# A change to a kernel

A Trainium2 kernel in raw Bass. Each change is traced through the code before it is run; then its result is given, and at the end why.

## The inputs

The reference program's inputs, by name, type and shape:

~~~text
L0_attn_x: float32 [4, 512, 128]
L0_attn_qkv_w: float32 [384, 128]
L0_attn_proj_w: float32 [128, 128]
L0_attn_proj_b: float32 [128]
L0_attn_slopes: float32 [16]
L0_ffn_w1_w: float32 [512, 128]
L0_ffn_w1_s: float32 [512]
L0_ffn_w2_w: float32 [512, 128]
L0_ffn_w2_s: float32 [512]
L0_ffn_h1_w: float32 [512, 512]
L0_ffn_h1_s: float32 [512]
L0_ffn_h2_w: float32 [512, 512]
L0_ffn_h2_s: float32 [512]
L0_ffn_w3_w: float32 [128, 512]
L0_ffn_w3_s: float32 [128]
L1_attn_ln_w: float32 [128]
L1_attn_ln_b: float32 [128]
L1_attn_proj_W: float32 [128, 128]
L1_attn_proj_b: float32 [128]
L1_attn_fconv_W: float32 [128, 128]
L1_attn_fconv_b: float32 [128]
L1_attn_bconv_W: float32 [128, 128]
L1_attn_bconv_b: float32 [128]
L1_attn_deltaBC_W: float32 [96, 128]
L1_attn_dt_W: float32 [128, 64]
L1_attn_dt_b: float32 [128]
L1_attn_A_log: float32 [128, 16]
L1_attn_D: float32 [128]
L1_ffn_w_router: float32 [8, 128]
L1_ffn_w_gate: float32 [256, 128]
L1_ffn_w_down: float32 [8, 128, 256]
L2_attn_Mq: float32 [128, 512]
L2_attn_Mk: float32 [128, 512]
L2_attn_Mv: float32 [128, 128]
L2_ffn_r1_w: float32 [64, 134]
L2_ffn_r1_b: float32 [64]
L2_ffn_r2_w: float32 [32, 64]
L2_ffn_w_up: float32 [32, 512, 128]
L2_ffn_w_down: float32 [32, 128, 256]
L2_ffn_a_up: float32 [16, 256, 128]
L2_ffn_a_down: float32 [16, 128, 128]
L3_attn_w_q: float32 [128, 128]
L3_attn_w_k: float32 [128, 128]
L3_attn_w_v: float32 [128, 128]
L3_attn_w_o: float32 [128, 128]
L3_ffn_gate_weight: float32 [8, 128]
L3_ffn_W1: float32 [8, 128, 512]
L3_ffn_b1: float32 [8, 512]
L3_ffn_W2: float32 [8, 512, 128]
L3_ffn_b2: float32 [8, 128]
L3_ffn_Ws1: float32 [128, 512]
L3_ffn_bs1: float32 [512]
L3_ffn_Ws2: float32 [512, 128]
L3_ffn_bs2: float32 [128]
~~~

## The kernel

This version passes the check below. Parts that the changes do not touch are left out, as marked.

~~~python
import concourse.bass as bass
from concourse import mybir
from contextlib import ExitStack
import numpy as np
F32 = mybir.dt.float32
BF16 = mybir.dt.bfloat16
I32 = mybir.dt.int32
U32 = mybir.dt.uint32
ALU = mybir.AluOpType
ACT = mybir.ActivationFunctionType
AX = mybir.AxisListType
B = 4
N = 512
T = B * N
C = 128
# ... lines 16 to 19 left out
def cols(i, size=N):
    return bass.ds(i * size, size)
def spread(ap, size):
    return ap.unsqueeze(2).to_broadcast([ap.shape[0], ap.shape[1], size])
class Core:
# ... lines 25 to 29 left out
    def sb(self, ctx, name, shape, dt=F32):
        return ctx.enter_context(self.nc.sbuf_tensor(name, shape, dt))
    def ps(self, ctx, name, shape, dt=F32):
        return ctx.enter_context(self.nc.psum_tensor(name, shape, dt))
    def sem(self, name, software_dma=False):
        ctx = self.ctx if self.stage_ctx is None else self.stage_ctx
# ... lines 36 to 40 left out
    def flag(self, name):
        return self.sem(name, software_dma=True)
# ... lines 43 to 59 left out
def layernorm_stage(core, xT, tag, out=None, prefetch=None, wide_range=False):
    out = xT if out is None else out
# ... lines 62 to 126 left out
HD = C // HEADS
# ... lines 128 to 132 left out
STACK = HD * SLICES
GROUP = 4
# ... lines 135 to 141 left out
LEAST_AT = 96
PAIRS_OF_TILES = QT - 1
LOWER_ROWS = LEAST_ROWS + 9 * PAIRS_OF_TILES
HALF_AT = 64
# ... lines 146 to 149 left out
RING_BANKS = 3
# ... lines 151 to 157 left out
def attention_stage(core, A, xT, tag, alibi, first):
    nc = core.nc
    with ExitStack() as mem:
# ... lines 161 to 166 left out
        def load_weights(sp):
            sp.dma_start(M["wqkv"][:, :, :], A[f"{tag}_wqkv"]).then_inc(M["w_loaded"], 16)
            sp.dma_start(M["rope"][:, :, :], A[f"{tag}_rope"]).then_inc(M["w_loaded"], 16)
            if not first:
# ... lines 171 to 174 left out
        if not first:
            layernorm_stage(core, xT, f"{tag}_ln", prefetch=load_weights)
        attend(core, A, xT, tag, M, alibi, (load_weights, load_out_weights) if first else None)
def attend(core, A, xT, tag, M, alibi, loads):
# ... lines 179 to 183 left out
    def flag(name):
        return core.flag(f"{tag}_{name}")
# ... lines 186 to 238 left out
    for x in range(TOTAL):
        if 0 <= x - LAG < ATT_STEPS:
            uses += [("turned", x - LAG, 0), ("turned", x - LAG, 1)]
# ... lines 242 to 252 left out
    with ExitStack() as mem:
# ... lines 254 to 285 left out
        t_ps = core.ps(mem, f"{tag}_t_ps", [P, RING_BANKS, N])
# ... lines 287 to 291 left out
        def bank(*use):
            return t_ps[:, use_of[use] % RING_BANKS, :]
# ... lines 294 to 304 left out
        def _(sp):
# ... lines 306 to 326 left out
            def place(k):
# ... lines 328 to 331 left out
                for r in range(LEAST_ROWS):
                    if alibi:
                        rows = stack[LEAST_AT + r:LEAST_AT + r + 1, 0, g * GROUP:(g + 1) * GROUP, :]
                    else:
                        rows = stack[STACK + r:HALF_AT + STACK + r + 1:HALF_AT, 0, 2 * g:2 * g + 2, :]
                    sp.dma_start(rows.rearrange("e h (t p) -> e (h t) p", p=P),
# ... lines 338 to 391 left out
        def _(pe):
            def free_bank(*use):
# ... lines 394 to 397 left out
                if kind == "turned":
# ... lines 399 to 435 left out
            def turned(y, e):
# ... lines 437 to 439 left out
                out = bank("turned", y, e)
# ... lines 441 to 447 left out
                free_bank("turned", y, e)
# ... lines 449 to 508 left out
            for x in range(TOTAL):
# ... lines 510 to 516 left out
                if 0 <= y < ATT_STEPS:
                    turned(y, 0)
                if alibi and x < ATT_STEPS:
                    score(x, 1)
                if 0 <= y < ATT_STEPS:
                    turned(y, 1)
# ... lines 523 to 527 left out
        def _(act):
            def copy_high(i):
                wait(act, rotated, i + 1)
                wait(act, stored, 16 * 6 * i)
                nc.scalar.activation(parts[:, :, 0, :], prod[:, :, 0, :], ACT.Copy).then_inc(high, 1)
            def copy_middle(i):
                wait(act, rest, i + 1)
                nc.scalar.activation(parts[:, :, 1, :], prod[:, :, 0, :], ACT.Copy).then_inc(middle, 1)
            def keep_v(i):
# ... lines 537 to 541 left out
                nc.scalar.activation(vpad[:, i % 2, :, :, 0:HD],
                                     bank("between", i - 1, VALUES_AT).rearrange("p (t h d) -> p t h d", t=KT, h=HEADS),
                                     ACT.Copy).then_inc(v_kept, 1)
            def make_bias(h):
                nc.scalar.activation(bias[:, h, :], window[:, :], ACT.Copy,
                                     scale=slopes[:, h:h + 1]).then_inc(bias_ready, 1)
            def make_alibi(h):
                below = slice(LEAST_AT, LEAST_AT + LOWER_ROWS)
                wait(act, factors_ready, 2)
                for a in range(2):
                    nc.scalar.activation(stack[below, a, h, :], pattern[below, a, :], ACT.Copy,
                                         scale=factor[below, a, h:h + 1]).then_inc(alibi_ready, 1)
            def keep_least(k, src):
                wait(act, least_turned_ps, k + 1)
                wait(act, least_split, k - 1)
                nc.scalar.activation(least_turned[:, k % 2, :], src[0:U, 0:P], ACT.Copy).then_inc(turned_kept, 1)
            def exps(y, e):
# ... lines 559 to 561 left out
                nc.scalar.activation(probs[:, y % PROB_RING, e, :], bank("turned", y, e), ACT.Exp,
                                     scale=-1.0).then_inc(probs_ready, 1)
            def keep_values(k):
                wait(act, values_turned, k - 1)
                wait(act, sums_ready, KT * (k + 1))
                nc.scalar.activation(values[:, k % 2, :], o_ps[:, :], ACT.Copy).then_inc(values_kept, 1)
# ... lines 568 to 583 left out
            for x in range(TOTAL):
# ... lines 585 to 610 left out
                if i > 0 and s == HEADS_AT + 1:
                    wait(act, heads_turned, i)
                    nc.scalar.activation(headsT[:, :], bank("between", i, HEADS_AT), ACT.Copy).then_inc(headsT_kept, 1)
        @block.vector
        def _(dve):
# ... lines 616 to 630 left out
            def least_of(x):
# ... lines 632 to 648 left out
                else:
                    wait(dve, scores_ready, x + 1)
                    both = slice(unit(0, u), unit(1, u) + 1, GROUP_STEPS)
                    nc.vector.tensor_reduce(least[:, k % 2, both], s_ps[:, 2 * (x % 2):2 * (x % 2) + 2, :], axis=AX.X,
                                            op=ALU.min).then_inc(least_ready, 1)
            def normalise(k, src):
# ... lines 655 to 661 left out
                mine = heads[:, :, g * GROUP * HD:(g + 1) * GROUP * HD].rearrange("p t (h d) -> p t h d", d=HD)
# ... lines 663 to 665 left out
                nc.vector.tensor_tensor(mine, sums[:, :, :, 0:HD], weights, ALU.mult).then_inc(normalised, 1)
# ... lines 667 to 718 left out
        def _(pool):
# ... lines 720 to 748 left out
            if alibi:
# ... lines 750 to 752 left out
                for g in range(GROUPS):
                    mine = slice(g * GROUP, (g + 1) * GROUP)
                    nc.gpsimd.tensor_tensor(slopes_diag[:, :, mine, :],
                                            core.ident[:, :].unsqueeze(1).unsqueeze(1).to_broadcast(shape),
                                            slope_parts[:, :, mine].unsqueeze(3).to_broadcast(shape),
# ... lines 758 to 769 left out
def gated_mlp_stage(core, A, xT):
# ... lines 771 to 782 left out
    with ExitStack() as mem:
# ... lines 784 to 803 left out
        def _(pe):
# ... lines 805 to 817 left out
            def first(i):
# ... lines 819 to 832 left out
            with pe.Fori(0, B - 1) as i:
                first(i)
                up(i + 1)
                second_and_out(i)
            first(B - 1)
# ... lines 838 to 887 left out
DT_RANK = 64
BC = 2 * STATES
# ... lines 890 to 896 left out
def ssm_stage(core, A, xT):
    nc = core.nc
    with ExitStack() as mem:
        sb = lambda name, shape, dt=F32: core.sb(mem, f"s_{name}", shape, dt)
# ... lines 901 to 1011 left out
        def _(pe):
            def prepare(j, s):
# ... lines 1014 to 1035 left out
                if s in (10, 11):
                    r = s - 10
                    rows = slice(r * DT_RANK, (r + 1) * DT_RANK)
                    wait(pe, rank_ready, j + 1)
                    wait(pe, terms_ready, 4 * j + 2 + r)
                    nc.tensor.matmul(prep[:, :], wdt[rows, :], rank[rows, :], start=True,
# ... lines 1042 to 1097 left out
        def _(act):
            def prepare(j, s):
# ... lines 1100 to 1148 left out
                if s == 17:
                    wait(act, added_up, j - 1)
                    nc.scalar.activation(doubled[:, j % 2, :], xT[:, cols(j)], ACT.Copy, scale=2.0).then_inc(doubled_ready, 1)
                if s == 9:
                    wait(act, rank_ps_ready, j + 1)
                    nc.scalar.activation(rank[:, :], prep[:, :], ACT.Copy).then_inc(rank_ready, 1)
                if s in (12, 13, 14):
# ... lines 1156 to 1158 left out
                    nc.scalar.activation(parts[:, n, :], prep[0:BRANCHES * BC, :], ACT.Copy).then_inc(part_ready, 1)
            def keep_b(p):
                wait(act, b_ready, p + 1)
                wait(act, input_ready, p - B_RING + 1)
                nc.scalar.activation(bs[:, p % B_RING, :, :], b_ps[:, :, :], ACT.Copy).then_inc(b_kept, 1)
# ... lines 1164 to 1295 left out
def moe_route(core, xT, wr, tri, ones, iota, loaded, combine):
    nc = core.nc
    E = EXPERTS
# ... lines 1299 to 1304 left out
    with ExitStack() as mem:
# ... lines 1306 to 1335 left out
        def _(dve):
# ... lines 1337 to 1343 left out
            then(nc.vector.tensor_reduce(most[:, :], logits_ps[:, :, :], axis=AX.X, op=ALU.max))
# ... lines 1345 to 1347 left out
            then(nc.vector.tensor_reduce(total[:, :], gates[:, :, :], axis=AX.X, op=ALU.add))
# ... lines 1349 to 1371 left out
            then(nc.vector.tensor_reduce(total[:, :], gates[:, :, :], axis=AX.X, op=ALU.add))
# ... lines 1373 to 1375 left out
def moe_experts(core, xT, wg, wd, loaded, combine):
    nc = core.nc
    E = EXPERTS
# ... lines 1379 to 1385 left out
    turned = core.sem("m_turned")
    added = core.sem("m_added")
    with ExitStack() as mem:
# ... lines 1389 to 1393 left out
        t_ps = core.ps(mem, "m_t_ps", [P, N])
        block = mem.enter_context(core.block())
        @block.tensor
        def _(pe):
            pe.wait_ge(loaded, START + 32)
            with pe.Fori(0, B) as i:
# ... lines 1400 to 1404 left out
                for t in range(NT + 1):
# ... lines 1406 to 1416 left out
                    if t > 0:
                        pe.wait_ge(step, START + (i * NT + t) * E)
                        nc.tensor.transpose(t_ps[:, (t - 1) * P:t * P], mixed[:, (t - 1) % 2, :],
                                            core.ident[:, :]).then_inc(turned, 1)
# ... lines 1421 to 1428 left out
        def _(dve):
            with dve.Fori(0, B) as i:
                nc.vector.tensor_copy(weight[:, :, :], combine[:, bass.ds(i * NT, NT), :]).then_inc(combined, 1)
                dve.wait_ge(combined, START + i + 1)
                for t in range(NT):
                    dve.wait_ge(y_ready, START + NT * i + t + 1)
                    dve.wait_ge(turned, START + NT * i + max(t - 1, 0))
# ... lines 1436 to 1445 left out
                dve.wait_ge(turned, START + NT * (i + 1))
                nc.vector.tensor_tensor(xT[:, cols(i)], t_ps[:, :], xT[:, cols(i)], ALU.add).then_inc(added, 1)
QH = 8
QK = 64
# ... lines 1450 to 1459 left out
def query_softmax_stage(core, A, xT):
# ... lines 1461 to 1482 left out
    with ExitStack() as mem:
# ... lines 1484 to 1521 left out
        def _(pe):
# ... lines 1523 to 1548 left out
            def scores(g):
# ... lines 1550 to 1557 left out
                for e in range(2):
                    rows = slice(e * QK, (e + 1) * QK)
                    last = nc.tensor.matmul(banks[:, e, :], k[rows, i % 2, h, 2 * t:2 * t + 2, :],
                                            q[rows, i % 2, :, tok], start=True, stop=True)
# ... lines 1562 to 1586 left out
        def _(act):
            def prepare(j, s):
# ... lines 1589 to 1594 left out
                if s == 4 + PROJS:
                    wait(act, v_ps_ready, j + 1)
                    nc.scalar.activation(v[:, j % 2, :, :, :],
                                         p_ps[:, :].rearrange("p (h u d) -> p u h d", h=QH, u=Q_UNITS),
                                         ACT.Copy).then_inc(v_kept, 1)
# ... lines 1600 to 1617 left out
                if s == 1:
                    wait(pool, centred_ready, j + 1)
                    nc.gpsimd.tensor_tensor(square[:, :], centred[:, :], centred[:, :],
                                            ALU.mult).then_inc(square_ready, 1)
            def scale(d):
                wait(pool, v_kept, d // QH + 1)
                wait(pool, inverse_ready, d + 1)
                wait(pool, out_ready, d - 1)
                nc.gpsimd.tensor_tensor(
                    vs[:, d % 2, :, :, :], v[:, d // QH % 2, :, :, :],
                    inverse[:, d, :].unsqueeze(2).unsqueeze(3).to_broadcast([P, Q_UNITS, QH, VD]),
                    ALU.mult).then_inc(scaled_ready, 1)
            for s in range(Q_SLOTS):
                prepare(0, s)
            for g in range(Q_GROUPS):
                d, t = divmod(g, Q_PAIRS)
                if t == 1 and d > 0:
                    scale(d - 1)
                if g // Q_SLOTS + 1 < B:
                    prepare(g // Q_SLOTS + 1, g % Q_SLOTS)
            scale(Q_HEADS - 1)
        @block.vector
        def _(dve):
            def keep(j, n):
                wait(dve, proj_ready, PROJS * j + n + 1)
                a, b = divmod(n, Q_UNITS)
                if a == 0:
                    nc.vector.tensor_scalar(q[:, j % 2, b, :], proj_bank(j, n), QK ** -0.5, None,
                                            ALU.mult).then_inc(proj_kept, 1)
                else:
                    nc.vector.tensor_copy(k[:, j % 2, :, b, :],
                                          proj_bank(j, n).rearrange("p (h t) -> p h t", h=QH)).then_inc(proj_kept, 1)
            def prepare(j, s):
                if s == 0:
                    wait(dve, mean_ready, j + 1)
                    nc.vector.tensor_tensor(centred[:, :], xT[:, cols(j)], p_ps[:, :],
                                            ALU.subtract).then_inc(centred_ready, 1)
                if s == 3:
                    wait(dve, rstd_ready, j + 1)
                    nc.vector.tensor_tensor(xT[:, cols(j)], centred[:, :], rstd[:, :],
                                            ALU.mult).then_inc(normed_ready, 1)
                if 4 <= s < 4 + PROJS:
                    keep(j, s - 4)
            def invert(d):
                wait(dve, probs_ready, Q_UNITS * (d + 1))
                nc.vector.reciprocal(inverse[:, d, :], sums[:, d, :]).then_inc(inverse_ready, 1)
            def add(n):
                wait(dve, out_ready, Q_HALF * (n + 1))
                x = xT[:, cols(n, Q_HALF * HTOK)].rearrange("p (h t) -> p h t", h=Q_HALF)
                nc.vector.scalar_tensor_tensor(out=x, in0=o_ps[:, :, 0, :], scalar=mask[:, 0:1], in1=x,
                                               op0=ALU.mult, op1=ALU.add).then_inc(even_added, 1)
                wait(dve, even_added, n + 1)
                nc.vector.scalar_tensor_tensor(out=x, in0=o_ps[:, :, 1, :], scalar=mask[:, 1:2], in1=x,
                                               op0=ALU.mult, op1=ALU.add).then_inc(added, 1)
            for s in range(Q_SLOTS):
                prepare(0, s)
            wait(dve, loaded, 48)
            for g in range(Q_GROUPS):
                i, s = divmod(g, Q_SLOTS)
                d, t = divmod(g, Q_PAIRS)
                wait(dve, scores_ready, g + 1)
                nc.vector.tensor_reduce(most[:, g, :], score_banks(g), axis=AX.X, op=ALU.max,
                                        negate=True).then_inc(most_ready, 1)
                if t == 1 and d > 0:
                    invert(d - 1)
                if t == 0 and d > Q_HALF + 1 and d % Q_HALF == 2:
                    add(d // Q_HALF - 1)
                if i + 1 < B:
                    prepare(i + 1, s)
            invert(Q_HEADS - 1)
            add(Q_HEADS // Q_HALF - 1)
X_EXPERTS = 32
X_CAP = T * 5 // (4 * X_EXPERTS)
X_GROUPS = 16
X_INTER = 256
X_ROUTER = C // 2
PART_ROWS = 32
STAT_ROWS = 3 * PART_ROWS
ADAPTER_SCALE = 0.05
TAKEN = -2.0
# ... lines 1698 to 1704 stand in the diff
    rows_dram = nc.dram_tensor("x_rows", (T, X_ROW), F32).ap()
    results_dram = nc.dram_tensor("x_results", (2 * T, C), F32).ap()
    w_loaded = core.flag("x_w_loaded")
    r_loaded = core.flag("x_r_loaded")
    rows_stored = core.flag("x_rows_stored")
    results_zeroed = core.flag("x_results_zeroed")
    with ExitStack() as mem:
        wu = core.sb(mem, "x_wu", [C, X_EXPERTS, 2 * X_INTER])
        wd = core.sb(mem, "x_wd", [P, X_EXPERTS, X_INTER // P, C])
        wau = core.sb(mem, "x_wau", [C, X_GROUPS, 2 * P])
        wad = core.sb(mem, "x_wad", [P, X_GROUPS, C])
        iota = core.sb(mem, "x_iota", [P, TT, X_EXPERTS])
        fetch_at = core.sb(mem, "x_fetch_at", [X_CAP, X_EXPERTS], I32)
        gone = core.sb(mem, "x_gone", [X_CAP, X_EXPERTS])
        with ExitStack() as routing:
            r1x = core.sb(routing, "x_r1x", [C, X_ROUTER])
            r1s = core.sb(routing, "x_r1s", [STAT_ROWS, X_ROUTER])
            pick = core.sb(routing, "x_pick", [C, 4, 2])
            r1b = core.sb(routing, "x_r1b", [X_ROUTER, 1])
            r2 = core.sb(routing, "x_r2", [X_ROUTER, X_EXPERTS])
            chunk = core.sb(routing, "x_chunk", [P, 1])
            xt = core.sb(routing, "x_xt", [P, TT, X_ROW])
            hT = core.sb(routing, "x_hT", [X_ROUTER, T])
            def load_weights(sp):
                for dst, name in ((r1x[:, :], "x_r1x"), (r1s[:, :], "x_r1s"), (r1b[:, :], "x_r1b"),
                                  (pick[:, :, :], "x_pick"), (r2[:, :], "x_r2"), (iota[:, :, :], "x_iota"),
                                  (chunk[:, :], "x_chunk")):
                    sp.dma_start(dst, A[name]).then_inc(r_loaded, 16)
                for dst, name in ((wu[:, :, :], "x_wu"), (wau[:, :, :], "x_wau"), (wd[:, :, :, :], "x_wd"),
                                  (wad[:, :, :], "x_wad")):
                    half = dst.shape[1] // 2
                    for n in range(2):
                        sp.dma_start(dst[:, n * half:(n + 1) * half], A[name][:, n * half:(n + 1) * half]) \
                            .then_inc(w_loaded, 16)
            layernorm_stage(core, xT, "x_ln", prefetch=load_weights)
            sparse_stats(core, xT, r1x, r1s, r1b, pick, r_loaded, xt, hT)
            sparse_route(core, A, xt, hT, r2, iota, chunk, r_loaded, fetch_at, gone, rows_dram, results_dram,
                         rows_stored, results_zeroed)
        sparse_experts(core, xT, rows_dram, results_dram, wu, wd, wau, wad, iota, fetch_at, gone,
                       w_loaded, rows_stored, results_zeroed)
def sparse_stats(core, xT, r1x, r1s, r1b, pick, loaded, xt, hT):
    nc = core.nc
    turned = core.sem("x_turned")
    kept = core.sem("x_kept")
    mean_ready = core.sem("x_mean")
    centred_ready = core.sem("x_centred")
    squares_ready = core.sem("x_squares")
    sizes_ready = core.sem("x_sizes_ready")
    small_ready = core.sem("x_small")
    sums_ready = core.sem("x_sums_ready")
    ends_ready = core.sem("x_ends")
    ends_turned = core.sem("x_ends_turned")
    cleared = core.sem("x_stats_cleared")
    stats_kept = core.sem("x_stats_kept")
    hidden_ready = core.sem("x_hidden")
    with ExitStack() as mem:
        statsT = core.sb(mem, "x_statsT", [STAT_ROWS, T])
        centred = core.sb(mem, "x_xc", [C, T])
        squares = core.sb(mem, "x_sq", [C, 2, T])
        sizes = core.sb(mem, "x_sizes", [C, T])
        small = core.sb(mem, "x_small_sb", [C, T])
        ends = core.sb(mem, "x_ends_sb", [P, TT, 2])
        a_ps = core.ps(mem, "x_a_ps", [P, T])
        b_ps = core.ps(mem, "x_b_ps", [P, T])
        block = mem.enter_context(core.block())
        ENDS, ROOTS, MEANS = (slice(n * PART_ROWS, n * PART_ROWS + 2) for n in range(3))
        @block.tensor
        def _(pe):
            for i in range(B):
                nc.tensor.matmul(b_ps[:, cols(i)], core.avg[:, :], xT[:, cols(i)], start=True,
                                 stop=True).then_inc(mean_ready, 1)
            for t in range(TT):
                nc.tensor.transpose(a_ps[:, t * P:(t + 1) * P], xT[:, t * P:(t + 1) * P],
                                    core.ident[:, :]).then_inc(turned, 1)
            pe.wait_ge(loaded, 16 * 7)
            pe.wait_ge(centred_ready, START + B)
            for rows, first, second, ready, value in (
                    (MEANS, (0, xT[:, :]), (1, small[:, :]), small_ready, 1),
                    (ROOTS, (2, squares[:, 1, :]), (3, squares[:, 0, :]), squares_ready, 2)):
                pe.wait_ge(ready, START + value)
                for i in range(B):
                    for (n, src), start in ((first, True), (second, False)):
                        last = nc.tensor.matmul(b_ps[rows, cols(i)], pick[:, n, :], src[:, cols(i)],
# ... lines 1788 to 1800 left out
        def _(act):
            nc.scalar.activation(sizes[:, :], xT[:, :], ACT.Abs).then_inc(sizes_ready, 1)
            nc.scalar.activation(squares[:, 1, :], xT[:, :], ACT.Square).then_inc(squares_ready, 1)
            for i in range(B):
                act.wait_ge(turned, START + (TT // B) * (i + 1))
                nc.scalar.activation(xt[:, 4 * i:4 * i + 4, 0:C], a_ps[:, cols(i)].rearrange("p (t c) -> p t c", c=C),
                                     ACT.Copy).then_inc(kept, 1)
# ... lines 1808 to 1811 left out
            nc.scalar.activation(statsT[MEANS, :], b_ps[MEANS, :], ACT.Copy).then_inc(stats_kept, 1)
# ... lines 1813 to 1821 left out
        def _(dve):
# ... lines 1823 to 1829 left out
            nc.vector.tensor_reduce(ends[:, :, 0], xt[:, :, 0:C], axis=AX.X, op=ALU.min)
            nc.vector.tensor_reduce(ends[:, :, 1], xt[:, :, 0:C], axis=AX.X, op=ALU.max).then_inc(ends_ready, 1)
# ... lines 1832 to 1834 left out
def sparse_route(core, A, xt, hT, r2, iota, chunk, loaded, fetch_at, gone, rows_dram, results_dram,
                 rows_stored, results_zeroed):
    nc = core.nc
    E, CAP, CH = X_EXPERTS, X_CAP, X_CHUNKS
# ... lines 1839 to 1849 left out
    with ExitStack() as mem:
# ... lines 1851 to 1863 left out
        listed = core.sb(mem, "x_listed", [P, 2, CAP])
        where = core.sb(mem, "x_where", [P, CAP], U32)
        wheref = core.sb(mem, "x_wheref", [P, CAP])
        merged = core.sb(mem, "x_merged", [E, 2, CH * CAP])
        left = core.sb(mem, "x_left", [E, CH * CAP])
        best = core.sb(mem, "x_best", [E, 8])
        lists = core.sb(mem, "x_lists_sb", [E, CAP])
        fetchf = core.sb(mem, "x_fetchf", [CAP, E])
# ... lines 1872 to 1876 left out
        def _(sp):
# ... lines 1878 to 1883 left out
            sp.dma_start(rows_dram.rearrange("(t p) c -> p t c", p=P), xt[:, :, :]).then_inc(rows_stored, 16)
# ... lines 1885 to 1887 left out
        def _(pe):
# ... lines 1889 to 1897 left out
            nc.tensor.transpose(lists_ps[0:CAP, 0:E], lists[:, :], core.ident[0:E, 0:E]).then_inc(lists_turned, 1)
# ... lines 1899 to 1901 left out
            nc.scalar.activation(probs[:, :, :], score[:, :, :], ACT.Exp).then_inc(exp_ready, 1)
        @block.gpsimd
        def _(pool):
            nc.gpsimd.memset(zero[:, :], 0.0).then_inc(zeroed, 1)
        @block.vector
        def _(dve):
            done = [0]
            def then(instruction):
                instruction.then_inc(step, 1)
                done[0] += 1
                dve.wait_ge(step, done[0])
            dve.wait_ge(loaded, 16 * 7)
            dve.wait_ge(logits_ready, 1)
            then(nc.vector.tensor_reduce(most[:, :], logits_ps[:, :, :], axis=AX.X, op=ALU.max))
            nc.vector.tensor_tensor(score[:, :, :], logits_ps[:, :, :], spread(most[:, :], E),
                                    ALU.subtract).then_inc(shifted_ready, 1)
            dve.wait_ge(exp_ready, 1)
            then(nc.vector.tensor_reduce(total[:, :], probs[:, :, :], axis=AX.X, op=ALU.add))
            then(nc.vector.reciprocal(total[:, :], total[:, :]))
            then(nc.vector.tensor_tensor(probs[:, :, :], probs[:, :, :], spread(total[:, :], E), ALU.mult))
            for t in range(TT):
                last = nc.vector.max(top[:, t, :], probs[:, t, :])
            then(last)
            for t in range(TT):
                last = nc.vector.max_index(index[:, t, :], top[:, t, :], probs[:, t, :])
            then(last)
            then(nc.vector.tensor_copy(indexf[:, :, :], index[:, :, :]))
            for k in range(2):
                last = nc.vector.tensor_tensor(hits[:, k, :, :], iota[:, :, :], spread(indexf[:, :, k], E),
                                               ALU.is_equal)
            then(last)
            then(nc.vector.tensor_tensor(mask[:, :, :], hits[:, 0, :, :], hits[:, 1, :, :], ALU.add))
            then(nc.vector.tensor_tensor(probs[:, :, :], probs[:, :, :], mask[:, :, :], ALU.mult))
            for c in range(CH):
                some = slice(c * TT // CH, (c + 1) * TT // CH)
                last = nc.vector.scalar_tensor_tensor(out=quarters[:, :, c * E:(c + 1) * E], in0=mask[:, some, :],
                                                      scalar=-1.0, in1=probs[:, some, :], op0=ALU.add, op1=ALU.add)
            last.then_inc(score_ready, 1)
            then(nc.vector.tensor_tensor(total[:, :], top[:, :, 0], top[:, :, 1], ALU.add))
            then(nc.vector.reciprocal(total[:, :], total[:, :]))
            for k in range(2):
                nc.vector.tensor_tensor(xt[:, :, X_WEIGHT + k], top[:, :, k], total[:, :], ALU.mult)
            nc.vector.tensor_copy(xt[:, :, X_FIRST], indexf[:, :, 0])
            dve.wait_ge(place_loaded, 16)
            nc.vector.tensor_copy(xt[:, :, X_PLACE], place[:, :]).then_inc(payload_ready, 1)
            dve.wait_ge(score_turned, 1)
            then(nc.vector.tensor_copy(work[:, :], turn_ps[:, :]))
            for n in range(CAP // 8):
                some = slice(8 * n, 8 * n + 8)
                then(nc.vector.max(listed[:, 0, some], work[:, :]))
                then(nc.vector.max_index(where[:, some], listed[:, 0, some], work[:, :]))
                if n + 1 < CAP // 8:
                    then(nc.vector.match_replace(work[:, :], listed[:, 0, some], work[:, :], TAKEN))
            then(nc.vector.tensor_copy(wheref[:, :], where[:, :]))
            then(nc.vector.tensor_scalar(listed[:, 1, :], wheref[:, :], chunk[:, 0:1], None, ALU.add))
            for c in range(CH):
                last = nc.vector.tensor_copy(merged[:, :, c * CAP:(c + 1) * CAP], listed[c * E:(c + 1) * E, :, :])
            then(last)
            for n in range(CAP // 8):
                before = merged[:, 0, :] if n == 0 else left[:, :]
                then(nc.vector.max(best[:, :], before))
                then(nc.vector.match_replace(left[:, :], best[:, :], before, TAKEN))
            then(nc.vector.tensor_scalar(left[:, :], left[:, :], TAKEN, None, ALU.is_equal))
            then(nc.vector.scalar_tensor_tensor(out=left[:, :], in0=merged[:, 0, :], scalar=0.0, in1=left[:, :],
                                                op0=ALU.is_ge, op1=ALU.mult))
            then(nc.vector.tensor_tensor(left[:, :], left[:, :], merged[:, 1, :], ALU.mult))
            for n in range(CAP // 8):
                some = slice(8 * n, 8 * n + 8)
                last = nc.vector.max(lists[:, some], left[:, :])
                if n + 1 < CAP // 8:
                    then(last)
                    then(nc.vector.match_replace(left[:, :], lists[:, some], left[:, :], TAKEN))
            last.then_inc(lists_ready, 1)
            dve.wait_ge(lists_turned, 1)
            then(nc.vector.tensor_scalar(fetchf[:, :], lists_ps[0:CAP, 0:E], -1.0, 0.0, ALU.add, ALU.max))
            nc.vector.tensor_copy(fetch_at[:, :], fetchf[:, :])
            nc.vector.tensor_scalar(gone[:, :], lists_ps[0:CAP, 0:E], 0.0, X_GONE, ALU.is_equal, ALU.mult)
def sparse_experts(core, xT, rows_dram, results_dram, wu, wd, wau, wad, iota, fetch_at, gone,
                   w_loaded, rows_stored, results_zeroed):
    nc = core.nc
# ... lines 1982 to 1991 stand in the diff
    silu_ready = core.flag("x_silu")
    act_ready = core.flag("x_act")
    down_ready = core.flag("x_down")
    place_step = core.flag("x_place_step")
    weighed = core.flag("x_weighed")
    placed = core.flag("x_placed")
    result_ready = core.flag("x_result")
    results_loaded = [core.flag(f"x_results_loaded{i}") for i in range(B)]
    mixed = core.flag("x_mixed")
# ... lines 2001 to 2011 stand in the diff
        put_at = core.sb(mem, "x_put_at", [CAP, E], I32)
        y = core.sb(mem, "x_y", [P, 2, TT, C])
        t_ps = [core.ps(mem, f"x_t_ps{n}", [P, N]) for n in range(2)]
        up_ps = [core.ps(mem, f"x_up_ps{n}", [P, N]) for n in range(3)]
        d_ps = [core.ps(mem, f"x_d_ps{n}", [P, N]) for n in range(2)]
        y_ps = up_ps + t_ps[:1]
        block = mem.enter_context(core.block())
        def units():
            for g in range(G):
                yield g, None
                for e in range(PAIR * g, PAIR * (g + 1)):
                    yield g, e
# ... lines 2024 to 2031 stand in the diff
                    .then_inc(results_loaded[i], 16)
# ... lines 2033 to 2059 stand in the diff
            def turn(g):
                if g >= 2:
# ... lines 2062 to 2069 stand in the diff
                g, e = UNITS_ALL[n]
                if e is None:
                    pe.wait_ge(kept, g + 1)
                if n >= 3:
                    pe.wait_ge(act_ready, n - 2)
                first, count = (0, PAIR) if e is None else (e % PAIR, 1)
                src = slotsT[:, g % 2, first * CAP:(first + count) * CAP]
                tiles = 2 if e is None else 2 * JT
                for m in range(tiles):
                    w = wau[:, g, m * P:(m + 1) * P] if e is None else wu[:, e, m * P:(m + 1) * P]
                    last = nc.tensor.matmul(up_ps[n % 3][:, m * count * CAP:(m + 1) * count * CAP], w, src,
                                            start=True, stop=True)
                last.then_inc(up_ready, 1)
            def down(n):
                g, e = UNITS_ALL[n]
                if e is None:
                    return
                pe.wait_ge(act_ready, n + 1)
                if e >= 2:
                    pe.wait_ge(result_ready, e - 1)
                here = n % (2 * UNITS_G)
                adapter = (n - 1 - e % PAIR) % (2 * UNITS_G)
                for j in range(JT):
                    nc.tensor.matmul(d_ps[e % 2][0:CAP, 0:C], hid[:, here, j * CAP:(j + 1) * CAP], wd[:, e, j, :],
                                     start=(j == 0), stop=False)
                nc.tensor.matmul(d_ps[e % 2][0:CAP, 0:C], hid[:, adapter, e % PAIR * CAP:(e % PAIR + 1) * CAP],
                                 wad[:, g, :], start=False, stop=True).then_inc(down_ready, 1)
            turn(0)
            pe.wait_ge(w_loaded, 16 * 8)
            for n in range(len(UNITS_ALL) + 1):
                if n < len(UNITS_ALL):
                    up(n)
                    g, e = UNITS_ALL[n]
                    if e is None and g + 1 < G:
                        turn(g + 1)
                if n:
                    down(n - 1)
            for i in range(B):
                pe.wait_ge(mixed, i + 1)
                for t in range(CT):
                    last = nc.tensor.transpose(y_ps[i][:, t * P:(t + 1) * P], y[:, 0, i * CT + t, :], core.ident[:, :])
                last.then_inc(mixed_turned, 1)
        @block.scalar
        def _(act):
            def result(n):
                g, e = UNITS_ALL[n]
                if e is None:
# ... lines 2117 to 2125 stand in the diff
                    act.wait_ge(up_ready, n + 1)
                    if n >= 2:
                        act.wait_ge(act_ready, n - 1)
                    nc.scalar.activation(silu[:, n % 2, :], up_ps[n % 3][:, 0:PAIR * CAP], ACT.Silu) \
                        .then_inc(silu_ready, 1)
                if n >= 2:
                    result(n - 2)
        @block.vector
        def _(dve):
            done = [0]
            def then(instruction):
                instruction.then_inc(place_step, 1)
                done[0] += 1
                dve.wait_ge(place_step, done[0])
            def keep(g):
                dve.wait_ge(turned, g + 1)
                if g >= 2:
                    dve.wait_ge(up_ready, UNITS_G * (g - 1))
# ... lines 2144 to 2153 stand in the diff
                nc.vector.tensor_tensor(weight[:, 1, mine], second[:, mine], rows[:, :, X_WEIGHT + 1], ALU.mult)
                then(nc.vector.scalar_tensor_tensor(out=placef[:, mine], in0=second[:, mine], scalar=float(T),
                                                    in1=rows[:, :, X_PLACE], op0=ALU.mult, op1=ALU.add))
                nc.vector.tensor_tensor(weight[:, 0, mine], weight[:, 0, mine], weight[:, 1, mine],
                                        ALU.add).then_inc(weighed, 1)
                then(nc.vector.tensor_tensor(placef[:, mine], placef[:, mine], gone[:, mine], ALU.add))
                nc.vector.tensor_copy(put_at[:, mine], placef[:, mine]).then_inc(placed, 1)
            keep(0)
            for n in range(len(UNITS_ALL)):
                g, e = UNITS_ALL[n]
                dve.wait_ge(silu_ready, n + 1)
                if n >= 2 * UNITS_G:
                    dve.wait_ge(down_ready, PAIR * (n // UNITS_G - 1))
                nc.vector.scalar_tensor_tensor(
                    out=hid[:, n % (2 * UNITS_G), :], in0=up_ps[n % 3][:, PAIR * CAP:2 * PAIR * CAP],
                    scalar=ADAPTER_SCALE if e is None else 1.0, in1=silu[:, n % 2, :], op0=ALU.mult,
                    op1=ALU.mult).then_inc(act_ready, 1)
                if e is None and g + 1 < G:
                    keep(g + 1)
                if e is not None and e % SOME == 0:
                    weigh(e // SOME)
            for i in range(B):
                dve.wait_ge(results_loaded[i], 16)
                mine = y[:, 0, i * CT:(i + 1) * CT, :]
                nc.vector.tensor_tensor(mine, mine, y[:, 1, i * CT:(i + 1) * CT, :], ALU.add).then_inc(mixed, 1)
                if i > 0:
                    dve.wait_ge(mixed_turned, i)
                    nc.vector.tensor_tensor(xT[:, cols(i - 1)], y_ps[i - 1][:, :], xT[:, cols(i - 1)], ALU.add)
            dve.wait_ge(mixed_turned, B)
            nc.vector.tensor_tensor(xT[:, cols(B - 1)], y_ps[B - 1][:, :], xT[:, cols(B - 1)], ALU.add)
CH_EXPERTS = 8
CH_HID = 512
CH_HT = CH_HID // P
CH_ALL = CH_EXPERTS + 1
CHOSEN = 2 * T
SEARCH_STEPS = 16
TRIES = 3
PART_AT = 32
GATE_ROWS = 3 * PART_AT
def choice_stage(core, A, xT):
    with ExitStack() as mem:
        M = {"gates": core.sb(mem, "c_gates", [GATE_ROWS, T]),
             "gates_b": core.sb(mem, "c_gates_b", [GATE_ROWS, T], BF16),
             "w1": core.sb(mem, "c_w1", [C, CH_ALL, CH_HID]),
             "w2": core.sb(mem, "c_w2", [P, CH_ALL, CH_HT, C]),
             "b1": core.sb(mem, "c_b1", [P, CH_ALL, CH_HT]),
             "bs2": core.sb(mem, "c_bs2", [C, 1]),
             "kept": core.sb(mem, "c_kept", [C, T])}
        wr = core.sb(mem, "c_wr", [C, CH_EXPERTS])
        tri = core.sb(mem, "c_tri", [P, P])
        ones = core.sb(mem, "c_ones", [P, P])
        ones_b = core.sb(mem, "c_ones_b", [P, P], BF16)
        bits = core.sb(mem, "c_bits", [P, SEARCH_STEPS, TRIES], I32)
        unit = core.sb(mem, "c_unit", [P, SEARCH_STEPS])
        w_loaded = core.sem("c_w_loaded")
        loaded = core.sem("c_loaded")
        shared_loaded = core.sem("c_shared_loaded")
        w1, w2, b1, bs2, E = M["w1"], M["w2"], M["b1"], M["bs2"], CH_EXPERTS
        def load_weights(sp):
            for dst, name in ((wr[:, :], "c_wr"), (tri[:, :], "tri"), (ones[:, :], "ones"),
                              (ones_b[:, :], "c_ones_b"), (bits[:, :, :], "c_bits"), (unit[:, :], "c_unit")):
                sp.dma_start(dst, A[name]).then_inc(loaded, 16)
            for dst, src in ((w1[:, E, :], A["c_w1"][:, E]), (w2[:, E, :, :], A["c_w2"][:, E]),
                             (b1[:, :, :], A["c_b1"]), (bs2[:, :], A["c_bs2"])):
                sp.dma_start(dst, src).then_inc(shared_loaded, 16)
            sp.dma_start(w1[:, 0:E, :], A["c_w1"][:, 0:E]).then_inc(w_loaded, 16)
            sp.dma_start(w2[:, 0:E, :, :], A["c_w2"][:, 0:E]).then_inc(w_loaded, 16)
        layernorm_stage(core, xT, "c_ln", prefetch=load_weights)
        choice_route(core, xT, M, wr, tri, ones, ones_b, bits, unit, loaded, shared_loaded)
        choice_experts(core, A, xT, M, w_loaded)
def choice_route(core, xT, M, wr, tri, ones, ones_b, bits, unit, loaded, shared_loaded):
    nc = core.nc
    E = CH_EXPERTS
    gates, gates_b, w1, w2, b1, bs2, kept = (M[n] for n in ("gates", "gates_b", "w1", "w2", "b1", "bs2", "kept"))
    logits_ready = core.sem("c_logits")
    shifted_ready = core.sem("c_shifted")
    exp_ready = core.sem("c_exp")
    count_ready = core.sem("c_count")
    total_ready = core.sem("c_total")
    equal_ready = core.sem("c_equal")
    places_ready = core.sem("c_places")
    padded = core.sem("c_padded")
    gate_ready = core.sem("c_gate")
    gate_turned = core.sem("c_gate_turned")
    gates_copied = core.sem("c_gates_copied")
    step = core.sem("c_step")
    tried = core.sem("c_tried")
    passed = core.sem("c_passed")
    grown = core.sem("c_grown")
    threshold_ready = core.sem("c_threshold")
    up_ready = core.sem("c_shared_up")
    gelu_ready = core.sem("c_shared_gelu")
    down_ready = core.sem("c_shared_down")
    y_copied = core.sem("c_shared_copied")
    with ExitStack() as mem:
        most = core.sb(mem, "c_most", [P, TT])
        shifted = core.sb(mem, "c_shifted_sb", [P, TT, E])
        scores = core.sb(mem, "c_scores", [P, TT, E])
        total = core.sb(mem, "c_total_sb", [P, TT])
        above = core.sb(mem, "c_above", [P, TT, E])
        equal = core.sb(mem, "c_equal_sb", [P, TT, E])
        scratch = core.sb(mem, "c_scratch", [P, TRIES, TT * E])
        threshold = core.sb(mem, "c_threshold_sb", [P, 1], I32)
# ... lines 2257 to 2263 left out
        before = core.sb(mem, "c_before", [P, E])
# ... lines 2265 to 2323 left out
        def _(act):
            def copy_y(i):
                act.wait_ge(down_ready, START + CH_HT * (i + 1))
                nc.scalar.activation(kept[:, cols(i)], y_ps[:, :], ACT.Copy).then_inc(y_copied, 1)
# ... lines 2328 to 2342 left out
            for i in range(B):
                act.wait_ge(gates_copied, START + i + 1)
                nc.scalar.activation(gates_b[:, cols(i)], gates[:, cols(i)], ACT.Copy)
# ... lines 2346 to 2352 left out
        def _(dve):
# ... lines 2354 to 2360 left out
            then(nc.vector.tensor_reduce(most[:, :], logits_ps[:, :, :], axis=AX.X, op=ALU.max))
# ... lines 2362 to 2365 left out
            then(nc.vector.tensor_reduce(total[:, :], scores[:, :, :], axis=AX.X, op=ALU.add))
# ... lines 2367 to 2369 left out
            with dve.Fori(0, SEARCH_STEPS) as i:
                dve.wait_ge(threshold_ready, START + i + 1)
                nc.vector.tensor_tensor(trial[:, :], threshold[:, 0:1].to_broadcast([P, TRIES]),
                                        bits[:, bass.ds(i, 1), :].rearrange("p i n -> p (i n)"),
# ... lines 2374 to 2383 left out
                nc.vector.tensor_scalar(growth[:, :], enough[:, :], unit[:, bass.ds(i, 1)], None,
# ... lines 2385 to 2425 left out
    E = CH_EXPERTS
# ... lines 2427 to 2552 left out
def lay_ssm(I):
# ... lines 2554 to 2562 left out
    rows = np.arange(3 * BC)[:, None, None] % BC == np.arange(BC)[None, :, None]
    L["s_select"] = np.broadcast_to(rows, (3 * BC, BC, P)).astype(mybir.dt.np(BF16))
# ... lines 2565 to 2633 left out
def attention0_stage(core, A, xT):
    attention_stage(core, A, xT, "a0", alibi=True, first=True)
def attention3_stage(core, A, xT):
    attention_stage(core, A, xT, "a3", alibi=False, first=False)
# ... lines 2638 to 2649 left out
        core = Core(nc, ctx)
        xT = core.sb(ctx, "xT", [C, T])
        core.ident = core.sb(ctx, "ident", [P, P])
        core.avg = core.sb(ctx, "avg", [P, P])
        core.eps = core.sb(ctx, "eps", [P, 1])
        core.one = core.sb(ctx, "one", [P, 1])
        core.centre = core.sb(ctx, "centre", [P, P])
        core.ones_row = core.sb(ctx, "ones_row", [P, N])
        core.x_loaded = core.flag("x_loaded")
        core.more_x_loaded = core.flag("more_x_loaded")
        def load_more_x(sp):
            sp.dma_start(xT[:, N:], A["x"][:, N:]).then_inc(core.more_x_loaded, 16)
        core.load_more_x = load_more_x
# ... lines 2663 to 2689 left out
def kernel(**inputs):
# ... lines 2691 to 2701 left out
    return result.results[0]["out_xT"].T.reshape(B, N, C)
~~~

## The check

Each version is built for the chip and then run in the instruction-level simulator with its race detector on. The run must end, and the outputs must be finite and agree with the reference within bounds. A version can fail by a data race, a semaphore race, a deadlock, NaN or inf, wrong values, a read of memory that it has not written, or a refusal by the build. The simulator fills memory that was never written with NaN and refuses most reads of bytes that still belong to an earlier tile. The race detector takes semaphore waits and drains, with what follows from them, as order. Queue order serves between TensorE's matmuls and transposes, except in the row-tile case below; on another engine it does not order a compute instruction's write after an earlier compute instruction's read, whatever the distance. It also counts as data races, when nothing orders them, two engines on one PSUM bank and 32-partition quadrant, reads included; two matmuls from different row tiles of one tiling mode into one bank and quadrant; and two Pool instructions in which different Q7 cores both read or both write the same 16 partitions, the cores being counted from each operand's start partition. A wait on an engine's compute instruction covers its earlier compute instructions. Most reads of SBUF or PSUM bytes last written under another tensor's name are refused, padding included.

## Change 1, to the kernel above

~~~diff
--- before.py
+++ after.py
@@ -1698,7 +1698,6 @@
 X_FIRST, X_WEIGHT, X_PLACE = C, C + 1, C + 3
 X_ROW = C + 4
 X_CHUNKS = P // X_EXPERTS
-X_RING = 8
 X_GONE = float(4 * T)
 def sparse_stage(core, A, xT):
     nc = core.nc
@@ -1982,10 +1981,10 @@
     E, G, CAP = X_EXPERTS, X_GROUPS, X_CAP
     JT = X_INTER // P
     PAIR = E // G
-    SOME = 2 * PAIR
+    SOME = PAIR
     CT = TT // B
-    fetched = [core.flag(f"x_fetched{n}") for n in range(X_RING)]
-    scattered = [core.flag(f"x_scattered{n}") for n in range(X_RING)]
+    fetched = [core.flag(f"x_fetched{n}") for n in range(E)]
+    scattered = core.flag("x_scattered")
     turned = core.flag("x_slots_turned")
     kept = core.flag("x_slots_kept")
     up_ready = core.flag("x_up")
@@ -2001,11 +2000,11 @@
     mixed_turned = core.flag("x_mixed_turned")
     UNITS_G = PAIR + 1
     with ExitStack() as mem:
-        got = core.sb(mem, "x_got", [CAP, X_RING, X_ROW])
+        got = core.sb(mem, "x_got", [CAP, E, X_ROW])
         slotsT = core.sb(mem, "x_slotsT", [C, 2, PAIR * CAP])
         silu = core.sb(mem, "x_silu_sb", [P, 2, PAIR * CAP])
         hid = core.sb(mem, "x_hid_sb", [P, 2 * UNITS_G, PAIR * CAP])
-        results = core.sb(mem, "x_results_sb", [CAP, X_RING, C])
+        results = core.sb(mem, "x_results_sb", [CAP, E, C])
         second = core.sb(mem, "x_second", [CAP, E])
         weight = core.sb(mem, "x_weight", [CAP, 2, E])
         placef = core.sb(mem, "x_placef", [CAP, E])
@@ -2024,8 +2023,7 @@
         UNITS_ALL = list(units())
         @block.sync
         def _(sp):
-            for n in range(X_RING):
-                sp.wait_ge(scattered[n], 16 * E // X_RING)
+            sp.wait_ge(scattered, 16 * E)
             parts = results_dram.rearrange("(k p t) c -> p k t c", k=2, p=P)
             for i in range(B):
                 sp.dma_start(y[:, :, i * CT:(i + 1) * CT, :], parts[:, :, i * CT:(i + 1) * CT, :]) \
@@ -2033,27 +2031,21 @@
         @block.gpsimd
         def _(pool):
             def fetch(e):
-                if e >= X_RING:
-                    pool.wait_ge(turned, (e - X_RING) // PAIR + 1)
-                    pool.wait_ge(weighed, (e - X_RING) // SOME + 1)
                 nc.gpsimd.indirect_dma_start(
-                    out=got[:, e % X_RING, :], out_offset=None, in_=rows_dram,
-                    in_offset=bass.IndirectOffsetOnAxis(ap=fetch_at[:, e:e + 1], axis=0)) \
-                    .then_inc(fetched[e % X_RING], 16)
+                    out=got[:, e, :], out_offset=None, in_=rows_dram,
+                    in_offset=bass.IndirectOffsetOnAxis(ap=fetch_at[:, e:e + 1], axis=0)).then_inc(fetched[e], 16)
             def scatter(e):
                 pool.wait_ge(placed, e // SOME + 1)
                 pool.wait_ge(result_ready, e + 1)
                 nc.gpsimd.indirect_dma_start(
                     out=results_dram, out_offset=bass.IndirectOffsetOnAxis(ap=put_at[:, e:e + 1], axis=0),
-                    in_=results[:, e % X_RING, :], in_offset=None, bounds_check=2 * T - 1,
-                    oob_is_err=False).then_inc(scattered[e % X_RING], 16)
+                    in_=results[:, e, :], in_offset=None, bounds_check=2 * T - 1,
+                    oob_is_err=False).then_inc(scattered, 16)
             pool.wait_ge(rows_stored, 16)
             pool.wait_ge(results_zeroed, 32)
-            for e in range(X_RING):
+            for e in range(E):
                 fetch(e)
             for e in range(E):
-                if e + X_RING < E:
-                    fetch(e + X_RING)
                 scatter(e)
         @block.tensor
         def _(pe):
@@ -2062,8 +2054,8 @@
                     pe.wait_ge(kept, g - 1)
                 for n in range(PAIR):
                     e = PAIR * g + n
-                    pe.wait_ge(fetched[e % X_RING], 16 * (e // X_RING + 1))
-                    last = nc.tensor.transpose(t_ps[g % 2][:, n * CAP:(n + 1) * CAP], got[:, e % X_RING, 0:C],
+                    pe.wait_ge(fetched[e], 16)
+                    last = nc.tensor.transpose(t_ps[g % 2][:, n * CAP:(n + 1) * CAP], got[:, e, 0:C],
                                                core.ident[0:CAP, 0:CAP])
                 last.then_inc(turned, 1)
             def up(n):
@@ -2117,9 +2109,7 @@
                     return
                 act.wait_ge(down_ready, e + 1)
                 act.wait_ge(weighed, e // SOME + 1)
-                if e >= X_RING:
-                    act.wait_ge(scattered[e % X_RING], 16 * (e // X_RING))
-                nc.scalar.activation(results[:, e % X_RING, :], d_ps[e % 2][0:CAP, 0:C], ACT.Copy,
+                nc.scalar.activation(results[:, e, :], d_ps[e % 2][0:CAP, 0:C], ACT.Copy,
                                      scale=weight[:, 0, e:e + 1]).then_inc(result_ready, 1)
             for n in range(len(UNITS_ALL) + 2):
                 if n < len(UNITS_ALL):
@@ -2144,10 +2134,9 @@
                 nc.vector.tensor_copy(slotsT[:, g % 2, :], t_ps[g % 2][:, 0:PAIR * CAP]).then_inc(kept, 1)
             def weigh(q):
                 mine = slice(q * SOME, (q + 1) * SOME)
-                first = q * SOME % X_RING
-                for n in range(SOME):
-                    dve.wait_ge(fetched[first + n], 16 * (q * SOME // X_RING + 1))
-                rows = got[:, first:first + SOME, :]
+                for e in range(q * SOME, (q + 1) * SOME):
+                    dve.wait_ge(fetched[e], 16)
+                rows = got[:, mine, :]
                 then(nc.vector.tensor_tensor(second[:, mine], rows[:, :, X_FIRST], iota[0:CAP, 0, mine], ALU.not_equal))
                 nc.vector.scalar_tensor_tensor(out=weight[:, 0, mine], in0=second[:, mine], scalar=0.0,
                                                in1=rows[:, :, X_WEIGHT], op0=ALU.is_equal, op1=ALU.mult)
~~~

### Trace

1. The diff in order.
   - `X_RING` goes.
   - `SOME` becomes `PAIR`.
   - `fetched` becomes E flags and `scattered` one flag.
   - `got` and `results` go from 8 slots to E.
   - SP waits once for `scattered`.
   - Pool `fetch` loses two waits and issues all fetches up front. `scatter` increments the single flag.
   - PE `turn` indexes `fetched[e]` and `got[:, e, 0:C]`.
   - ACT `result` loses its `scattered` wait.
   - DVE `weigh` waits for `fetched[e]` per expert and reads `got[:, mine, :]`.

2. Constants: T = 2048, E = 32, G = 16, PAIR = 2, CAP = 2048*5/128 = 80, X_ROW = 132, UNITS_G = 3. The old SOME was 4 and the new one is 2. There are 48 units, in the order (0,None),(0,0),(0,1),(1,None) and so on.

3. Does SBUF still hold everything?
   - `got` takes 32*132*4 = 16896 B (was 4224) and `results` 32*128*4 = 16384 B (was 4096).
   - The rest of the block: slotsT 1280, silu 1280, hid 6*160*4 = 3840, second/weight/placef/put_at 640, y 16384. The block sums to 56704 B.
   - The outer stage: wu 65536, wd 32768, wau 16384, wad 8192, iota 2048, fetch_at and gone 256, together 125184 B.
   - The core: xT 8192, ident, avg and centre 1536, ones_row 2048, small ones 8, together 11784 B.
   - The total is 193672 B. The Trainium skill's SBUF page gives about 208 KiB usable, 212992 B, so about 19 KB remains. Printed tensors fit, and the routing tensors have left their context by then.

4. Is the semaphore count a limit? `fetched` grows by 24 and `scattered` shrinks by 7, a net of +17. This block then holds 32+1 flags, 12 single flags (turned, kept, up, silu, act, down, place_step, weighed, placed, result, mixed, mixed_turned) and 4 `results_loaded`, 49 in all. The printed line of `sem` picks `stage_ctx` where there is one, which suggests release per stage. The allocator body is left out, and the semaphore limit cannot be tested against a full total. Nothing printed reaches it.

5. Pool removals: is any `got` slot overwritten while read? `fetch(e)` writes `got[:, e, :]` for e = 0..31, once each. Slot 0 is written only by e = 0, slot 17 only by e = 17, slot 31 only by e = 31. The lost waits on `turned` and `weighed` guarded only the reuse of a slot, and no reuse remains. `fetch_at` is finished in the previous block, and `pool.wait_ge(rows_stored, 16)` and `pool.wait_ge(results_zeroed, 32)` still stand before the first fetch.

6. `got` now reaches further into bytes that `xt` or `hT` held. Could a late DMA still read `xt` there? The store from `xt` raises `rows_stored`, which Pool awaits before any fetch. slotsT is written after `turned`, after `fetched`. silu, hid and results follow from slotsT. second, weight, placef and put_at follow `fetched` in `weigh`. y follows `scattered`. Each first write in the moved area therefore comes after `rows_stored` and `results_zeroed`.

7. PE in `turn(g)`: g = 0 waits `fetched[0]` and `fetched[1]` at 16, g = 8 waits 16 and 17, g = 15 waits 30 and 31. Each flag gets exactly one DMA with 16, so the full count means landed data, as the skill's DMA page requires. The transpose reads 80 partitions by 128 columns, all written by the fetch of 132 columns. The output at columns n*80..n*80+79 of `t_ps[g % 2]` is unchanged.

8. DVE `weigh(q)` is called when `e % SOME == 0`, now e = 0, 2, ..., 30, so q = 0..15. Slices are 0:2, 16:18 for q = 8, and 30:32 for q = 15. All 32 columns are covered. It waits for exactly the two flags of its slice. `rows[:, :, X_FIRST]`, `iota[0:CAP, 0, mine]` and `second[:, mine]` are all [80, 2]. The shapes agree, and the fp32 SBUF operands start at partition 0.

9. Hazards inside `weigh`: `second` is completed by `then`. Both weight products precede the `then` on `placef`, whose wait covers them, and only afterwards does the add read them. The add and the gone-add touch different tensors. The `then` on the gone-add precedes the copy to `put_at`. The next q uses different columns, so no write meets an earlier read.

10. Consumers: ACT waits `weighed >= e // SOME + 1`. For e = 0 and 1 this is 1, for e = 17 it is 9 and q = 8 raises it to 9, for e = 31 it is 16, the final value. Pool waits on `placed` by the same formula, and the sole `placed` increment per q makes 16. `result_ready >= e + 1` protects `results[:, e, :]`.

11. Can the more frequent `weigh` calls close a cycle? DVE at unit n = 1 (e = 0) has had `silu_ready >= 2`, increments `act_ready` to 2, then does weigh(0), needing only fetches 0 and 1. ACT does result(1) at its step n = 3. That step first needs `up_ready >= 4` and `act_ready >= 2`, already given without any result. At e = 30 (n = 46), weigh(15) awaits fetches 30 and 31, which Pool issued before all scatters. ACT result(46) then runs at step 48. PE `down` waits `result_ready >= e - 1`, for e = 31 value 30, supplied by e = 29 earlier. Fetches now depend on no consumer, so that part of the dependency graph has fewer edges than before.

12. ACT lost `act.wait_ge(scattered[...])`. `results[:, e, :]` is written once per e, so no scatter still reads a slot when it is rewritten. `d_ps[e % 2]` is released by `result_ready`, which is untouched.

13. One `scattered` flag for 32 DMAs in flight: the DMA page warns that partial counts can be filled by other DMAs. The only wait is 16 * 32 = 512, which equals all increments together. No strict subset meets it, so the SP read of `results_dram` follows every scatter.

14. Do scatters collide in DRAM? Rows are place + 2048*second; each token has one first and one second choice, so kept rows are distinct. Gone slots add 8192, above 4095, and are dropped. Scatters of different experts were unordered within the ring too, and their distinct rows settle it. Zeroing is ordered by `results_zeroed`.

15. The queue now receives 32 fetches of 80 rows back to back. The skill's hang page names descriptor overflow for complex patterns on the Pool queue. 32*80 = 2560 data descriptors of 16 B per side is about 41 KB against a carveout of 16 KiB in each of several partitions, which is ample. A use of `X_RING` in left-out lines cannot be seen; every printed one is replaced.

16. Weighing: no certain or possible fault was found. The riskiest new access is SP's read of `results_dram` after the merged flag, closed by `sp.wait_ge(scattered, 16 * E)`. The remaining doubt is the unseen semaphore allocation. The forecast is a pass.

Verdict before the run: it passes the check (chance of passing: 86 in 100).

### Result

The version passed the check. It also gave the right result on a Trainium2 chip.

## Why change 1 passed

A near version deadlocked:

~~~text
DeadlockException: Deadlock detected!
simulate(): machine quiescent with 8 timeline(s) still parked — deadlock:
  Core 0: DVE waits for ACT, ACT waits for DVE.
  The program has branches, so an instruction said to be still to come may never run.
  Core 0: DVE is stuck at I-11884 (TensorScalarPtr, kernel.py:2156): x_silu (Sem154) is 4 and must be >= 5. ACT I-11643 (Activation, kernel.py:2119) would add 1, but comes 2 instructions after I-11640, where ACT is stuck; 43 more instructions would add to it.
[cut]
~~~

From that version to this one:

~~~diff
--- before.py
+++ after.py
@@ -1982,5 +1982,5 @@
     JT = X_INTER // P
     PAIR = E // G
-    SOME = 2 * PAIR
+    SOME = PAIR
     CT = TT // B
     fetched = [core.flag(f"x_fetched{n}") for n in range(E)]
@@ -2160,5 +2160,5 @@
                 if e is None and g + 1 < G:
                     keep(g + 1)
-                if e is not None and e % SOME == SOME - 1:
+                if e is not None and e % SOME == 0:
                     weigh(e // SOME)
             for i in range(B):
~~~

The easiest break is a cycle between ACT and DVE. ACT issues `Silu` for unit n and then `result(n - 2)`, which runs `act.wait_ge(weighed, e // SOME + 1)`. So the weights for e = 0 (unit 1) must exist by ACT step 3, before ACT can issue the `Silu` of unit 4.

Here `if e is not None and e % SOME == 0` calls `weigh(0)` at unit 1. From ACT, DVE needs only `silu_ready` 2 for that. In general `weigh(q)` sits at unit 3q + 1, and `result` for e = 2q comes at ACT step 3q + 3.

The near version had `SOME = 2 * PAIR` and `e % SOME == SOME - 1`, so `weigh(0)` came after e = 3, unit 5. ACT finished four `Silu`s and, at step 3, stuck at I-11640, likely the `result` of e = 0 waiting for `weighed`. DVE stuck at I-11884, unit 4, with `x_silu` at 4 and 5 needed. The fifth increment, I-11643, stands behind ACT's stuck instruction. The rule comes from the code's own queue order and waits, and the message confirms the cycle. By count, either changed line alone would break it: `SOME = PAIR` with the old test gives `weigh(0)` at unit 2 (not run).

Removing the ring waits is safe because each `got` and `results` slot is written once, and SP waits for all 16 * 32 = 512 increments.

The trace in hindsight. The forecast was right. Step 11 decided it: `weigh(0)` at DVE unit 1 needs `silu_ready` 2, while ACT first needs `weighed` at its step 3, so no cycle closes. It gave the first and last trips; the general count, unit 3q + 1 against ACT step 3q + 3, agrees. Steps 5, 12 and 13 close the removed waits.

The recounted sums hold: 193672 B in SBUF, 49 flags in this block, a net of +17, and 512 on `scattered`.

Step 4 rested on the left-out body of `sem`, and step 15 on left-out lines for other uses of `X_RING`. The result settles both: the build found enough semaphores and no missing name. The chip run gave the right result with the 32 fetches issued back to back, which step 15 had raised as a descriptor doubt.

To carry over. When a change alters how many items one batch covers or at which item the batch is computed, count the producer's unit against the consumer's first wait, and check that the consumer still issues everything the producer needs before that wait.
